# A change to a kernel

A Trainium2 kernel in raw Bass. Each change is traced through the code before it is run; then its result is given, and at the end why.

## The inputs

From the reference program:

~~~python
kernel_name = 'mk_gnn_resnorm_d4_gnn_r64_8df693'
~~~

The reference program's inputs, by name, type and shape:

~~~text
x: float32 [100000, 64]
src: int32 [25000]
dst: int32 [25000]
edge_attr_16: float32 [25000, 16]
edge_weight: float32 [25000]
L0_gnn_W1: float32 [64, 80]
L0_gnn_W2: float32 [64, 64]
L0_gnn_attn: float32 [128]
L0_gnn_bias: float32 [64]
L1_gnn_W_phys: float32 [64, 64]
L1_gnn_W_neur: float32 [64, 64]
L1_gnn_att_w: float32 [128]
L1_gnn_channel_fusion: float32 []
L1_gnn_mlp_w1: float32 [128, 64]
L1_gnn_mlp_b1: float32 [128]
L1_gnn_mlp_w2: float32 [64, 128]
L1_gnn_mlp_b2: float32 [64]
L1_gnn_ln1_g: float32 [64]
L1_gnn_ln1_b: float32 [64]
L1_gnn_ln2_g: float32 [64]
L1_gnn_ln2_b: float32 [64]
L2_gnn_W: float32 [64, 64]
L2_gnn_b: float32 [64]
~~~

## The kernel

This version passes the check below. Parts that the changes do not touch are left out, as marked.

~~~python
import concourse.bass as bass
from concourse import mybir
from contextlib import ExitStack
fp32 = mybir.dt.float32
i32 = mybir.dt.int32
ALU = mybir.AluOpType
ACT = mybir.ActivationFunctionType
AX = mybir.AxisListType
def gnn_resnorm_kernel(nc, x, src, dst, edge_attr, edge_weight, W1, W2, attn, bias0, W_phys, W_neur, att_w,
                       fusion, mlp_w1, mlp_b1, mlp_w2, mlp_b2, ln1_g, ln1_b, ln2_g, ln2_b, L2_W, L2_b, out):
    N, D = x.shape
    E, DE = edge_attr.shape
    HID = mlp_w1.shape[0]
    P = 125
    TC = E // P
    GC = 8
    NG = TC // GC
    Q = GC // 2
    EW = Q * P
    QB = TC // 2
    GE = GC * P
    NB = 1024
    NBLK = -(-N // NB)
    RW = 136
    NL = 3
    EPS = 1e-5
# ... lines 27 to 34 left out
    GROUPS = range(NG)
    def dram(name, shape):
        return nc.dram_tensor(name, shape, fp32).ap()
# ... lines 38 to 41 left out
    x0tab, x2tab, x2none, x3tab = (dram(n, (r, D)) for n, r in (("x0tab", E + 1), ("x2tab", E), ("x2none", E), ("x3tab", E)))
    stab = dram("stab", (E, RW))
    carried = [dram(f"carried{l}", (2, TC, w * D)) for l, w in enumerate((1, 2, 1, 1))]
    ctx = ExitStack()
    with ctx:
# ... lines 47 to 49 left out
        def S(name):
            if name not in names:
                names[name] = ctx.enter_context(nc.semaphore(name))
            return names[name]
# ... lines 54 to 56 left out
        rr = u[:, :].rearrange("p (t w) -> p t w", w=RW)
        rdst, rsrc, rmisc = rr[:, :, 0:D], rr[:, :, D:2 * D], rr[:, :, 2 * D:RW]
        MASKS = 16
        FIRST_MASKED = (2 * TC * D - MASKS * 256 - TC * D) // (GC * D)
# ... lines 61 to 68 stand in the diff
        b_x1, b_h, b_s = ([sb(f"{n}{l}", [128, 512]) for l in LANES] for n in ("b_x1", "b_h", "b_s"))
        b_gl = [sb(f"b_gl{l}", [128, 1024]) for l in LANES]
        e_a, e_b, e_c, e_d, q_a, q_b = (sb(n, [128, 512]) for n in ("e_a", "e_b", "e_c", "e_d", "q_a", "q_b"))
        ring = [e_b, e_c, e_d]
        ea_t = [q_a[:, 0:128], q_a[:, 128:256]]
# ... lines 74 to 101 left out
        w_e = sb("w_e", [128, Q, 128])
        wef = w_e[0:1, :, :].rearrange("p q c -> p (q c)")
        prow, rowbuf = wef[:, 0:2 * TC].rearrange("p (f c) -> p f c", f=2), hwf[0:1, 0:TC + 1]
        sdot, vsum, rs_c = (sb(n, [P, 2, GC]) for n in ("sdot", "vsum", "rs_c"))
        r5c = sb("r5c", [P, TC])
        r6c = r5c
# ... lines 108 to 115 left out
        B0, G1, LB1, G2, LB2, MB2, MB1, L2B, FUS, EPSV, EPS2, CB0, CR, CT, C2, HB1, FUN = range(17)
        rowc = sb("rowc", [128, 4, D])
        R_ATT0, R_ATT1, R_B0, R_C2 = range(4)
# ... lines 119 to 122 left out
        pA, pB, pAB = ([bank(2 * l) for l in LANES], [bank(2 * l + 1) for l in LANES], [bank(2 * l, 2) for l in LANES])
        e0, e1 = bank(6), bank(7)
        def col(v, n=128):
            return vec[0:n, v:v + 1]
        def bc(a, d):
            return a.unsqueeze(2).broadcast_to((a.shape[0], a.shape[1], d))
        def t3(a, c=GC):
            return a.rearrange("p (c d) -> p c d", c=c)
        def row8(r):
            return rowc[0:P, r, :].unsqueeze(1).broadcast_to((P, GC, D))
        def grp(a, g):
            return a[:, g * GC:g * GC + GC]
        def play(*programs):
            at = [(next(p), j) for j, p in enumerate(programs)]
# ... lines 137 to 147 left out
        def unit(key, rank, text, after=(), **deps):
            steps = []
            for part in text.split(";"):
                name, eng, us, *rest = part.split()
                mark = {c: [r[1:] for r in rest if r[0] == c] for c in "+-<"}
                prev = mark["<"][0].split(",") if mark["<"] else [steps[-1][0]] if steps else []
                steps.append((name, eng, float(us), mark["+"], mark["-"], [(key, p, 0.0) for p in prev] + list(deps.get(name, ()))))
            steps[0][5].extend(after)
            units[key] = dict(rank=rank, steps={s_[0]: s_ for s_ in steps})
            order.append(key)
        MLP = ("w1 pe 1.3;gelu act 1.1;w2 pe 2.1;sq3 act .7;j3 pe 1.2;r3 act .7;mt dve .75;d pe 1.2;v dve .75;sq4 act .65;"
# ... lines 159 to 164 stand in the diff
            unit(("u2", g), 0, "t pool 12.2", [(("u2", g - 1) if g else ("u1", NG - 1), "t", 0)])
            p = [(("l0", g - 1), k, 0) for k in ("f", "fl", "s")] if g else [None] * 3
            unit(("l0", g), 2, "xt pe .5 +e0;xc act .6 -e0;et pe .4 +e0;ec act .35 -e0;f pe 2.2 +e1;fc act .6 -e1;fl dve .75;"
                 "s pe 1 +e0;out dve .2 -e0", [(("u1", g), "t", LANDED)], **(dict(xc=p[:1], fc=p[1:2], fl=p[2:]) if g else {}))
            unit(("l0d", g), 2, "a dve .75;b dve 1.45", [(("u2", g), "t", LANDED)] + ([(("l0d", g - 1), "b", 0)] if g else []))
# ... lines 170 to 177 left out
        def ends_unit(layer, after, **deps):
            us = .3 * GC if layer == 1 else .27 * GC
            both = " +e1" if layer == 1 else ""
            unit(("lay", layer), 0, ";".join(f"b{g} pe {us}" + (" +e0" + both if g == 0 else "") for g in GROUPS) +
                 ";scan dve {} -e0{};t pe 1 +e1;copy dve .5 -e1".format(4.5 if layer == 1 else 2.3, both.replace("+", "-")), after, **deps)
        ends_unit(0, [(("sm", 0), "wc", 0)])
        CARRIED = 3.5
# ... lines 185 to 194 stand in the diff
                after = list(after) + [(two, done, 0)]
                deps.setdefault("same", []).append((two, done, EDGES_IN))
            if layer != 1:
                one = ("main", n - 1)
                if g:
                    deps.setdefault("copy", []).append((one, "rows", 0))
            unit(("dst", g) if layer == 1 else ("main", n), 1, text, after, **deps)
# ... lines 202 to 218 left out
        for g in GROUPS:
# ... lines 220 to 224 left out
            unit(("rl", g), 0, "t sp 1.8", [(("rl", g - 1), "t", 0)] if g else [(("u4", NG - 1), "t", 2.5), (("prep2", 1), "d", 0)])
            unit(("u5", g), 0, "t pool 12.6", [(("u5", g - 1), "t", 0) if g else (("u4", NG - 1), "t", STORED)] +
                 [(("rl", g // 5 * 5 + 4), "t", 3.5)])
        unit(("l2w", 0), 0, "t dve 2.2", [(("rl", NG - 1), "t", 3.5), (("prep2", 1), "d", 0)])
        ends_unit(2, [(("l2w", 0), "t", 0)])
# ... lines 230 to 241 stand in the diff
                 ([(("dense", NBLK - 1 - k), "out", STORED) for k in range(3)] if g == 0 else []))
        ends_unit(3, [(("u6", 0), "t", LANDED), (("l3w", 0), "t", 0)], **{f"b{g}": [(("u6", g), "t", LANDED)] for g in GROUPS if g})
        for g in GROUPS:
# ... lines 245 to 251 left out
        for n in range(NBLK):
            unit(("dense", n), 2, "t pe .5 +lane;u act|dve .75;c pe 1.2;sq act .6;j pe 1.2;r act 1.3;h dve 1.45;" + MLP +
                 "sq5 act .75;j5 pe 1.2;r5 act .7 -lane;o dve .75;rows pe .5;out act|dve .7", [(("dense", n - 1), "t", 0)] if n else ())
        def in_turn(kind, first, last, only=None):
            for n in range(first + 1, last):
# ... lines 257 to 263 stand in the diff
            in_turn("main", layer * NG, layer * NG + NG)
        BUSY = ((IX["sort1"], IX["join"], 2.4), (IX["join"], IX["sort2"], 1.8), (IX["sort2"], IX["end"], 2.2))
        TABLES = {"gelu": 1, "g": 1, "exp": 2, "r": 3, "r3": 3, "r4": 3, "r5": 3, "rs": 3, "rst": 3}
# ... lines 267 to 285 left out
        def make_plan():
# ... lines 287 to 293 left out
            table = [3]
# ... lines 295 to 396 left out
        at, jobs = make_plan()
# ... lines 398 to 409 left out
        def stepped(ins):
            steps[0] += 1
            ins.then_inc(S("dve_step"), 1)
            return steps[0]
        def settled(dve):
            dve.wait_ge(S("dve_step"), steps[0])
# ... lines 416 to 440 left out
        def mlp_act(act, h, l, m, c, w):
# ... lines 442 to 446 left out
            nc.scalar.activation(b_gl[l][:, :].rearrange("p (b f) -> p b f", b=2)[:, :, 0:w],
                                 pAB[l].rearrange("p (b f) -> p b f", b=2)[:, :, 0:w], ACT.Gelu,
                                 bias=col(HB1)).then_inc(S(f"mlp_gelu{l}"), 1)
# ... lines 450 to 477 left out
        def dense_pe(pe, l, m, t, n):
# ... lines 479 to 492 left out
            nc.tensor.matmul(pA[l], blk_c[:, :], b_h[l][:, :], start=True, stop=True).then_inc(S(f"head_c{l}"), 1)
            yield t["j"]
            pe.wait_ge(S(f"squares{l}"), c + 1)
            nc.tensor.matmul(pB[l], blk_j[:, :], b_s[l][:, :], start=True, stop=True).then_inc(S(f"means{l}"), 1)
# ... lines 497 to 499 left out
            nc.tensor.matmul(pB[l], blk_j[:, :], b_s[l][:, :], start=True, stop=True).then_inc(S(f"means{l}"), 1)
# ... lines 501 to 503 left out
        def dense_act(act, l, m, t, n):
            c, o = squares_before(l, m), on["dense", n]
            if o["u"] == "act":
# ... lines 507 to 510 left out
                nc.scalar.activation(b_h[l][:, :], pB[l], ACT.Identity, bias=col(B0)).then_inc(S(f"head_u{l}"), 1)
            yield t["sq"]
            act.wait_ge(S(f"head_c{l}"), before(l, m, dense=1) + 1)
            nc.scalar.activation(b_s[l][:, :], pA[l], ACT.Square).then_inc(S(f"squares{l}"), 1)
# ... lines 515 to 517 left out
            nc.scalar.activation(b_gl[l][:, 512:1024], pB[l], ACT.Abs_reciprocal_sqrt, bias=col(EPS2),
                                 scale=1.0 + EPS).then_inc(S(f"rstds{l}"), 1)
# ... lines 520 to 522 left out
            nc.scalar.activation(b_s[l][:, :], b_h[l][:, :], ACT.Square, bias=col(C2)).then_inc(S(f"squares{l}"), 1)
            yield t["r5"]
            act.wait_ge(S(f"means{l}"), c + 4)
            nc.scalar.activation(b_s[l][:, :], pB[l], ACT.Abs_reciprocal_sqrt, bias=col(EPS2),
                                 scale=1.0 + EPS).then_inc(S(f"rstds{l}"), 1)
            if o["out"] == "act":
                yield t["out"]
                act.wait_ge(S(f"rows_ps{l}"), m + 1)
                nc.scalar.activation(b_gl[l][:, 0:512], pA[l], ACT.Identity).then_inc(S(f"rows_out{l}"), 1)
        def dense_dve(dve, l, m, t, n):
            c, o = squares_before(l, m), on["dense", n]
            if o["u"] == "dve":
# ... lines 535 to 538 left out
                nc.vector.tensor_scalar(b_h[l][:, :], pB[l], col(B0), None, ALU.add).then_inc(S(f"head_u{l}"), 1)
# ... lines 540 to 542 left out
            nc.vector.tensor_tensor(b_x1[l][:, :], pA[l], b_s[l][:, :], ALU.mult).then_inc(S(f"mlp_dve{l}"), 1)
# ... lines 544 to 548 left out
            if o["out"] == "dve":
                yield t["out"]
                dve.wait_ge(S(f"rows_ps{l}"), m + 1)
                nc.vector.tensor_copy(b_gl[l][:, 0:512], pA[l]).then_inc(S(f"rows_out{l}"), 1)
# ... lines 553 to 569 left out
        def src_pe(pe, l, m, t, g):
# ... lines 571 to 585 left out
            nc.tensor.matmul(pB[l][:, 0:EW], blk_j[:, :], b_s[l][:, 0:EW], start=True, stop=True).then_inc(S(f"means{l}"), 1)
# ... lines 587 to 590 left out
        def src_act(act, l, m, t, g):
# ... lines 592 to 597 left out
            nc.scalar.activation(b_s[l][:, 0:EW], pB[l][:, 0:EW], ACT.Square).then_inc(S(f"squares{l}"), 1)
# ... lines 599 to 602 left out
            if o["out"] == "act":
                yield t["out"]
                act.wait_ge(S(f"rows_ps{l}"), m + 1)
                nc.scalar.activation(b_gl[l][0:P, 0:512], pA[l][0:P, :], ACT.Identity).then_inc(S(f"rows_out{l}"), 1)
        def src_dve(dve, l, m, t, g):
# ... lines 608 to 610 left out
            nc.vector.tensor_copy(grp(score, g), pA[l][0:P, 0:GC]).then_inc(S("src_scores"), 1)
# ... lines 612 to 614 left out
            if o["out"] == "dve":
                yield t["out"]
                dve.wait_ge(S(f"rows_ps{l}"), m + 1)
                nc.vector.tensor_copy(b_gl[l][0:P, 0:512], pA[l][0:P, :]).then_inc(S(f"rows_out{l}"), 1)
        def table(t, g):
            return t[g * GE:g * GE + GE, :].rearrange("(p k) d -> p (k d)", p=P)
        def table3(t, g):
            return t[g * GE:g * GE + GE, :].rearrange("(p k) d -> p k d", p=P)
        CUT = 120
        def in_two(sp, o, a, s):
            sp.dma_start(o[0:CUT], a[0:CUT]).then_inc(s, 16)
            sp.dma_start(o[CUT:P], a[CUT:P]).then_inc(s, 16)
        def src_sp(sp, l, m, t, g):
            yield t["out"] + 1
            sp.wait_ge(S(f"rows_out{l}"), m + 1)
            sp.dma_start(table(x2none, g), b_gl[l][0:P, 0:512]).then_inc(S(f"rows_st{l}"), 16)
        def dst_pe(pe, l, m, t, g):
# ... lines 632 to 636 left out
            for q in range(Q):
                last_t = nc.tensor.transpose(pB[l][:, P * q:P * q + P], xd[0:P, GC * g + 2 * q:GC * g + 2 * q + 2, :],
                                             ident[0:P, 0:P])
            last_t.then_inc(S(f"head_t{l}"), 1)
            yield t["a"]
# ... lines 642 to 652 stand in the diff
            for h in range(2):
                last_o = nc.tensor.matmul(pA[l][64 * h:64 * h + 64, 0:EW], wpn[:, :], b_gl[l][:, 512 * h:512 * h + EW],
                                          start=True, stop=True)
            last_o.then_inc(S(f"dst_pe{l}"), 1)
            yield t["c"]
            pe.wait_ge(S(f"dst_act{l}"), 3 * before(l, m, dst=1) + 3)
            nc.tensor.matmul(pA[l][:, 0:EW], blk_c[:, :], b_x1[l][:, 0:EW], start=True, stop=False)
            nc.tensor.matmul(pA[l][:, 0:EW], blk_c[:, :], b_h[l][:, 0:EW], start=False, stop=True).then_inc(S(f"dst_pe{l}"), 1)
            yield t["j"]
            pe.wait_ge(S(f"squares{l}"), c + 1)
            nc.tensor.matmul(pB[l][:, 0:EW], blk_j[:, :], b_s[l][:, 0:EW], start=True, stop=True).then_inc(S(f"means{l}"), 1)
# ... lines 664 to 667 left out
        def dst_act(act, l, m, t, g):
# ... lines 669 to 673 left out
            nc.scalar.activation(b_x1[l][:, 0:EW], pB[l][:, 0:EW], ACT.Identity).then_inc(S(f"dst_act{l}"), 1)
            yield t["ag"]
            act.wait_ge(S("summed"), NG + g + 1)
            act.wait_ge(S(f"rows_st{l}"), 16 * before(l, m, dense=1, src=1))
            nc.scalar.activation(b_gl[l][:, :].rearrange("p (b f) -> p b f", b=2)[:, :, 0:EW],
                                 pAB[l].rearrange("p (b f) -> p b f", b=2)[:, :, 0:EW],
                                 ACT.Identity).then_inc(S(f"dst_act{l}"), 1)
            yield t["g"]
            act.wait_ge(S(f"dst_pe{l}"), 2 * d + 1)
            nc.scalar.activation(b_h[l][:, 0:EW], pA[l][:, 0:EW], ACT.Gelu).then_inc(S(f"dst_act{l}"), 1)
            yield t["sq"]
            act.wait_ge(S(f"dst_pe{l}"), 2 * d + 2)
            nc.scalar.activation(b_s[l][:, 0:EW], pA[l][:, 0:EW], ACT.Square).then_inc(S(f"squares{l}"), 1)
            yield t["r"]
            act.wait_ge(S(f"means{l}"), c + 1)
            rstd(l, EW).then_inc(S(f"rstds{l}"), 1)
            yield from mlp_act(act, t, l, m, c + 1, EW)
# ... lines 691 to 699 stand in the diff
            same_of(dve, n, vcd, g)
            yield t["h"]
            dve.wait_ge(S(f"rstds{l}"), c + 1)
            nc.vector.scalar_tensor_tensor(b_h[l][:, 0:EW], pA[l][:, 0:EW], col(G1), b_s[l][:, 0:EW], ALU.mult,
# ... lines 704 to 707 left out
            if g >= 2:
                dve.wait_ge(S(f"placed{g % 2}"), 128 * (g // 2))
                dve.wait_ge(S("x2_st"), 32 * (g - 1))
# ... lines 711 to 715 left out
            nc.vector.tensor_copy(r[:, :, 0:D], t3(pA[l][0:P, :])).then_inc(S(f"rows_out{l}"), 1)
        def dst_sp(sp, l, m, t, g):
            yield max(t["x"], at["src", g]["out"] + 5, at["u4", g - 2]["t"] + 14.5 if g >= 2 else 0)
            r = rec[g % 2][0:P, :].rearrange("p (c w) -> p c w", w=RW)
            if g >= 2:
                sp.wait_ge(S(f"placed{g % 2}"), 128 * (g // 2))
# ... lines 722 to 725 left out
            sp.wait_ge(S(f"rows_out{l}"), m + 1)
            if g:
                sp.wait_ge(S("x2_st"), 32 * g)
            in_two(sp, table3(x2tab, g), r[:, :, 0:D], S("x2_st"))
# ... lines 730 to 761 stand in the diff
            return n if n < NG else n - NG
        def main_pe(pe, n, t):
            layer = n // NG
            yield t["sum"]
            sum_pe(pe, n, t["sum"])
            yield t["rows"]
            pe.wait_ge(S("e0_free"), use("e0", t["sum"]) + 1)
            pe.wait_ge(S("e1_free"), use("e1", t["rows"]))
# ... lines 770 to 776 left out
        def main_act(act, n, t):
            k = n if n < NG else n - NG
            yield t["copy"]
            act.wait_ge(S("summed"), n + 1)
            if k:
                act.wait_ge(S("agg_rows"), k)
            nc.scalar.activation(e_a[:, 0:EW], e0[:, 0:EW], ACT.Identity).then_inc(S("e0_free"), 1)
# ... lines 784 to 809 left out
        def l0_act(act, t, g):
# ... lines 811 to 814 left out
            nc.scalar.activation(e_a[:, 0:EW], e0[:, 0:EW], ACT.Identity).then_inc(S("e0_free"), 1)
            yield t["ec"]
            act.wait_ge(S("l0_et"), g + 1)
            nc.scalar.activation(e_b[:, 0:P], e0[:, 0:P], ACT.Identity).then_inc(S("e0_free"), 1)
# ... lines 819 to 822 left out
            nc.scalar.activation(e_c[:, 0:EW], e1[:, 0:EW], ACT.Identity).then_inc(S("e1_free"), 1)
        def l0_dve(dve, t, g):
# ... lines 825 to 828 left out
            nc.vector.scalar_tensor_tensor(e_d[:, 0:EW], e_c[:, 0:EW], 0.01, e_c[:, 0:EW], ALU.mult, ALU.max).then_inc(
# ... lines 830 to 832 left out
            nc.vector.tensor_copy(grp(score, g), e0[0:P, 0:GC]).then_inc(S("e0_free"), 1)
# ... lines 834 to 841 left out
        def dot_row(dve, a, scratch, r, g):
            k = stepped(nc.vector.tensor_tensor(t3(scratch[0:P, :]), a, row8(r), ALU.mult))
            dve.wait_ge(S("dve_step"), k)
            dotted[0] = stepped(nc.vector.tensor_reduce(grp(r5c, g), t3(scratch[0:P, :]), AX.X, ALU.add))
        dotted = [0]
        def l0d_dve(dve, t, g):
# ... lines 848 to 850 left out
            dve.wait_ge(S("dve_step"), dotted[0])
            k = stepped(nc.vector.scalar_tensor_tensor(t3(q_b[0:P, :]), a, 0.01, a, ALU.mult, ALU.max))
            yield t["b"]
            dve.wait_ge(S("dve_step"), k)
            dot_row(dve, t3(q_b[0:P, :]), q_b, R_ATT0, g)
        def main0_dve(dve, n, t):
# ... lines 857 to 863 left out
            if g >= 2:
                dve.wait_ge(S(f"x0_st{g % 2}"), 32 * (g // 2))
            a0 = (e_b, e_c)[g % 2]
            nc.vector.tensor_tensor(t3(a0[0:P, :]), t3(e1[0:P, :]), row8(R_B0), ALU.add).then_inc(S("e1_free"), 1)
            yield t["add"]
            dve.wait_ge(S("e1_free"), use("e1", t["rows"]) + 1)
            a = xd[0:P, GC * g:GC * g + GC, :]
            nc.vector.tensor_tensor(a, a, t3(a0[0:P, :]), ALU.add).then_inc(S("xd_sum"), 1)
        def main0_sp(sp, n, t):
            yield t["out"] + 1
            sp.wait_ge(S("e1_free"), use("e1", t["rows"]) + 1)
            in_two(sp, table(x0tab, n), (e_b, e_c)[n % 2][0:P, :], S(f"x0_st{n % 2}"))
        def centre_dve(dve, a, j, sem, g):
            nc.vector.tensor_reduce(sdot[:, j, :], a, AX.X, ALU.add).then_inc(S(sem), 1)
            dve.wait_ge(S(sem), 2 * g + 1)
            nc.vector.scalar_tensor_tensor(a, bc(sdot[:, j, :], D), -1.0 / D, a, ALU.mult, ALU.add).then_inc(S(sem), 1)
        def xd1_dve(dve, t, g):
# ... lines 881 to 885 left out
            dve.wait_ge(S("dst_sq"), g + 1)
            nc.vector.tensor_reduce(vsum[:, 0, :], t3(q_b[0:P, :]), AX.X, ALU.add).then_inc(S("dst_var"), 1)
            yield t["mul"]
            dve.wait_ge(S("dst_rstd"), g + 1)
            nc.vector.tensor_tensor(a, a, bc(rs_c[:, 0, :], D), ALU.mult).then_inc(S("x1_dst"), 1)
# ... lines 891 to 893 left out
        def xd1_act(act, t, g):
            yield t["sq"]
            act.wait_ge(S("dst_centred"), 2 * g + 2)
            nc.scalar.activation(q_b[0:P, :], xd[0:P, GC * g:GC * g + GC, :].rearrange("p c d -> p (c d)"),
                                 ACT.Square).then_inc(S("dst_sq"), 1)
            yield t["rs"]
            act.wait_ge(S("dst_var"), g + 1)
            nc.scalar.activation(rs_c[:, 0, :], vsum[:, 0, :], ACT.Abs_reciprocal_sqrt, bias=col(EPSV, P),
                                 scale=1.0 / D).then_inc(S("dst_rstd"), 1)
        def x1s_dve(dve, t, g):
# ... lines 904 to 906 left out
            nc.vector.tensor_tensor(a, a, t3(ring[g % 3][0:P, :]), ALU.add).then_inc(S("xs_sum"), 1)
# ... lines 908 to 911 left out
            dve.wait_ge(S("src_sq"), g + 1)
            nc.vector.tensor_reduce(vsum[:, 1, :], t3(q_a[0:P, :]), AX.X, ALU.add).then_inc(S("src_var"), 1)
            yield t["mul"]
            dve.wait_ge(S("src_rstd"), g + 1)
            nc.vector.tensor_tensor(a, a, bc(rs_c[:, 1, :], D), ALU.mult).then_inc(S("x1_src"), 1)
        def x1s_act(act, t, g):
            yield t["sq"]
            act.wait_ge(S("src_centred"), 2 * g + 2)
# ... lines 920 to 925 left out
            nc.scalar.activation(rs_c[:, 1, :], vsum[:, 1, :], ACT.Abs_reciprocal_sqrt, bias=col(EPSV, P),
                                 scale=1.0 / D).then_inc(S("src_rstd"), 1)
# ... lines 928 to 1045 left out
        def softmax_dve(dve, t, m):
# ... lines 1047 to 1083 left out
            for h in range(2):
                ins = nc.vector.scalar_tensor_tensor(br3(m1)[:, h, :], br3(head_pen)[:, h, :] if m == 0 else br3(head_pen)[:, h, :],
# ... lines 1086 to 1096 left out
            for h in range(2):
                ins = nc.vector.scalar_tensor_tensor(br3(m2)[:, h, :], br3(tail_pen)[:, h, :], carry_b[:, h:h + 1],
# ... lines 1099 to 1112 left out
            for h in range(2):
                ins = nc.vector.scalar_tensor_tensor(br3(m1)[:, h, :], br3(head)[:, h, :], carry_b[:, h:h + 1], br3(m1)[:, h, :],
# ... lines 1115 to 1126 left out
            for h in range(2):
                ins = nc.vector.scalar_tensor_tensor(br3(m1)[:, h, :], br3(tailf)[:, h, :], carry_b[:, h:h + 1], br3(m1)[:, h, :],
# ... lines 1129 to 1193 left out
        def carry_dve(dve, t, layer):
# ... lines 1195 to 1204 left out
            for w in range(nw):
# ... lines 1206 to 1209 left out
                for n, (i, j) in enumerate(halves):
# ... lines 1211 to 1213 left out
                    dve.wait_ge(S("dve_step"), stepped(ins))
                for n, (i, j) in reversed(list(enumerate(halves))):
# ... lines 1216 to 1219 left out
                    dve.wait_ge(S("dve_step"), stepped(ins))
                nc.vector.tensor_tensor(f_[0:D, TC * w:TC * w + TC], q_a[0:D, o:o + TC], rflags[:, CONT, :], ALU.mult)
                ins = nc.vector.tensor_tensor(b_[0:D, TC * w:TC * w + TC], q_b[0:D, o + 1:o + 1 + TC], rflags[:, CONTN, :], ALU.mult)
# ... lines 1223 to 1238 left out
        def l2w_dve(dve, t):
# ... lines 1240 to 1245 left out
            dve.wait_ge(S("dve_step"), stepped(nc.vector.tensor_tensor(disd[:, :], diss[:, :], rmisc[0:P, :, 1], ALU.mult)))
# ... lines 1247 to 1253 left out
        def rload_sp(sp, t, g):
            yield t["t"]
            if g == 0:
                for j in range(2):
                    sp.wait_ge(S(f"placed{j}"), 128 * ((NG + 1 - j) // 2))
# ... lines 1259 to 1286 stand in the diff
            yield t["v"]
            dve.wait_ge(S("src_sq"), NG + g + 1)
# ... lines 1289 to 1302 stand in the diff
                act.wait_ge(S("x3_none"), g)
# ... lines 1304 to 1321 stand in the diff
            dve.wait_ge(S("x3_none"), g + 1)
            dve.wait_ge(*ringed(NG + g - 3))
            nc.vector.tensor_tensor(t3(ring[(NG + g) % 3][0:P, :]), rdst[0:P, GC * g:GC * g + GC, :], bc(grp(r6c, g), D),
                                    ALU.mult).then_inc(S("final_rows"), 1)
        def main3_dve(dve, n, t):
            g = n - 3 * NG
            slot = NG + g
            yield t["msg"]
            message(dve, n, rdst, rmisc[0:P, :, 0], g)
            yield t["same"]
            same_of(dve, n, vcs, g)
# ... lines 1333 to 1338 stand in the diff
            nc.vector.tensor_reduce(vsum[:, 1, :], t3(ring[(NG + slot) % 3][0:P, :]), AX.X, ALU.add).then_inc(S("src_var"), 1)
            yield t["fin"]
            dve.wait_ge(S("src_rstd"), NG + slot + 1)
            nc.vector.tensor_tensor(t3(ring[(NG + slot) % 3][0:P, :]), uu, bc(rs_c[:, 1, :], D), ALU.mult).then_inc(S("final_rows"), 1)
        def main3_act(act, n, t):
            g = n - 3 * NG
            slot = NG + g
            yield t["sq"]
            act.wait_ge(S("e1_free"), use("e1", t["rows"]) + 1)
            act.wait_ge(*ringed(NG + slot - 3))
            nc.scalar.activation(ring[(NG + slot) % 3][0:P, :], (q_a, q_b)[g % 2][0:P, :], ACT.Square).then_inc(S("src_sq"), 1)
            yield t["rs"]
            act.wait_ge(S("src_var"), NG + slot + 1)
            nc.scalar.activation(rs_c[:, 1, :], vsum[:, 1, :], ACT.Abs_reciprocal_sqrt, bias=col(EPSV, P),
                                 scale=1.0 / D).then_inc(S("src_rstd"), 1)
# ... lines 1354 to 1382 left out
        def index_sp(sp):
# ... lines 1384 to 1392 left out
            sp.dma_start(d[:, 0:128], dst[0:FLAT // 2].rearrange("(p f) -> p f", f=128)).then_inc(S("ix_in"), 16)
            sp.dma_start(d[0:rows_, 128:256], dst[FLAT // 2:FLAT // 2 + rows_ * 128].rearrange("(p f) -> p f", f=128)).then_inc(
                S("ix_in"), 16)
            sp.dma_start(d[rows_:rows_ + 1, 128:128 + over - rows_ * 128],
                         dst[FLAT // 2 + rows_ * 128:E].rearrange("(o f) -> o f", o=1)).then_inc(S("ix_in"), 16)
            sp.dma_start(sc_b.bitcast(i32).rearrange("q (h p) -> q h p", h=2), src.rearrange("(h q p) -> q h p", h=2, q=QB)).then_inc(
                S("src_in"), 16)
            sp.dma_start(br3(q_b[0:QB, 0:2 * P]), edge_weight.rearrange("(h q p) -> q h p", h=2, q=QB)).then_inc(S("src_in"), 16)
# ... lines 1401 to 1438 left out
        def index_dve(dve):
# ... lines 1440 to 1449 left out
            def ready():
                dve.wait_ge(S("dve_step"), step[0])
# ... lines 1452 to 1779 left out
        def prep2_act(act, t, k):
# ... lines 1781 to 1783 left out
            nc.scalar.activation(a, a, ACT.Abs_reciprocal_sqrt).then_inc(S("prep2_rs"), 1)
        def prep2_dve(dve, t, k):
            step = [0]
            def own(ins):
                step[0] = stepped(ins)
                dve.wait_ge(S("dve_step"), step[0])
            deg, rs, fin = (q_a[0:QB, 0:2 * P], q_b[0:QB, 0:2 * P], q_a[0:QB, 2 * P:4 * P]) if k == 0 else (None, None, q_b[0:QB, 0:2 * P])
            yield t["a"]
            dve.wait_ge(S("prep2_in"), (64, 96)[k])
            if k == 0:
                nc.vector.tensor_scalar(rs, deg, 1.0, None, ALU.max).then_inc(S("prep2_deg"), 1)
# ... lines 1795 to 1822 left out
        def prep2_pe(pe, t, k):
            fin = (q_a[0:QB, 2 * P:4 * P], q_b[0:QB, 0:2 * P])[k]
# ... lines 1825 to 1847 left out
        def srcix_dve(dve):
            yield T_SRC_IX
            dve.wait_ge(S("src_in"), 32)
            nc.vector.tensor_copy(q_a[0:QB, 0:2 * P], sc_b.bitcast(i32)).then_inc(S("src_f"), 1)
# ... lines 1852 to 1854 left out
            nc.vector.tensor_copy(ew[:, :], e1[0:P, TC:2 * TC]).then_inc(S("e1_free"), 1)
        MAIN = ([(g, at["main", g]) for g in GROUPS], [(n, at["main", n]) for n in range(2 * NG, 3 * NG)],
                [(n, at["main", n]) for n in range(3 * NG, 4 * NG)])
# ... lines 1858 to 1864 stand in the diff
            return [dict(dense=dense, src=src_, dst=dst_)[kind](eng, l, m, t, n)
                    for l in LANES for m, (t, kind, n) in enumerate(lane_jobs[l])]
        VECS = ((B0, bias0), (G1, ln1_g), (LB1, ln1_b), (G2, ln2_g), (LB2, ln2_b), (MB2, mlp_b2), (L2B, L2_b))
# ... lines 1868 to 1897 left out
        def setup_pe(pe):
# ... lines 1899 to 1914 left out
            nc.tensor.matmul(pB[1][:, 4:5], wt[0:D, W1T, :], vec[0:D, LB1:LB1 + 1], start=True, stop=True).then_inc(S("setup_ps"), 1)
        def setup_act(act):
            yield 37
            act.wait_ge(S("loaded"), LOADED)
            nc.scalar.activation(col(FUN), col(FUS), ACT.Sigmoid).then_inc(S("fusion"), 1)
        def setup_dve(dve):
            yield 40
            dve.wait_ge(S("setup_ps"), 1)
            nc.vector.tensor_copy(w1e_t[0:DE, :], pB[0][0:DE, 64:128]).then_inc(S("w1e_t"), 1)
# ... lines 1924 to 1940 left out
        def setup_sp(sp):
            yield 41
            sp.wait_ge(S("w1e_t"), 1)
            for c in range(GC):
                sp.dma_start(w_e[DE * c:DE * c + DE, c // 2, 64 * (c % 2):64 * (c % 2) + 64], w1e_t[0:DE, :]).then_inc(
# ... lines 1946 to 1949 left out
        def signs_dve(dve):
            step = [0]
            def own(ins):
                step[0] = stepped(ins)
                dve.wait_ge(S("dve_step"), step[0])
# ... lines 1955 to 1981 left out
        def _(pool):
# ... lines 1983 to 1990 left out
            def at(ap):
                return bass.IndirectOffsetOnAxis(ap=ap, axis=0)
            def gather(o, tab, ix, s, rows_n=None):
                kw = {} if rows_n is None else dict(bounds_check=rows_n - 1, oob_is_err=False)
                pool.indirect_dma_start(out=o, out_offset=None, in_=tab, in_offset=at(ix), **kw).then_inc(s, 16)
# ... lines 1996 to 2015 left out
            for k in range(2):
                pool.wait_ge(S(f"x0_st{k}"), 32 * ((NG + 1 - k) // 2))
# ... lines 2018 to 2028 left out
            for g in GROUPS:
# ... lines 2030 to 2033 left out
                for k in range(GC):
                    scatter(stab, E, rank_i[:, GC * g + k:GC * g + k + 1], rec[g % 2][0:P, RW * k:RW * k + RW], S(f"placed{g % 2}"))
            pool.wait_ge(S("x2_st"), 32 * NG)
            for g in GROUPS:
                pool.wait_ge(S(f"r_in{g // 5}"), 160)
                pool.wait_ge(*gathered(2, g - 2))
# ... lines 2040 to 2050 stand in the diff
            for l in LANES:
                pool.wait_ge(S(f"rows_st{l}"), 16 * before(l, len(lane_jobs[l]), dense=1, src=1))
            for n in range(2 * NG):
                pool.wait_ge(S("final_rows"), n + 1)
# ... lines 2055 to 2072 left out
        def _(act):
            setup_loads(act)
            act_programs = [setup_act(act)] + lanes(act, dense_act, src_act, dst_act)
            act_programs += [l0_act(act, at["l0", g], g) for g in GROUPS]
            act_programs += [softmax_act(act, at["sm", m], m) for m in range(2)]
# ... lines 2078 to 2084 stand in the diff
            nc.vector.memset(sfl.bitcast(i32), -1)
            nc.vector.memset(dfl.bitcast(i32), N)
            nc.vector.memset(wbd, 0.0)
            nc.vector.memset(att[:, :, :], 0.0)
# ... lines 2089 to 2096 left out
            dve.wait_ge(S("dve_step"), stepped(dve.drain()))
            nc.vector.memset(blk_j[0:64, 0:64], 1.0 / D)
            nc.vector.memset(blk_j[64:128, 64:128], 1.0 / D)
            dve.wait_ge(S("dve_step"), stepped(dve.drain()))
            dve.wait_ge(S("pool_c"), 2)
            nc.vector.tensor_tensor(blk_c[:, :], ident[:, :], blk_j[:, :], ALU.subtract).then_inc(S("consts"), 1)
            dve_programs = [srcix_dve(dve), signs_dve(dve), setup_dve(dve), index_dve(dve)]
            dve_programs += [prep_dve(dve, at["prep", k], k, (vcd, vcs)[k]) for k in range(2)]
            dve_programs += lanes(dve, dense_dve, src_dve, dst_dve)
            dve_programs += [l0_dve(dve, at["l0", g], g) for g in GROUPS] + [l0d_dve(dve, at["l0d", g], g) for g in GROUPS]
            dve_programs += [softmax_dve(dve, at["sm", m], m) for m in range(2)]
            dve_programs += [carry_dve(dve, at["lay", layer], layer) for layer in range(4)]
            dve_programs += [prep2_dve(dve, at["prep2", k], k) for k in range(2)]
# ... lines 2110 to 2116 stand in the diff
        'L1_gnn_W_phys', 'L1_gnn_W_neur', 'L1_gnn_att_w', 'L1_gnn_channel_fusion', 'L1_gnn_mlp_w1', 'L1_gnn_mlp_b1',
        'L1_gnn_mlp_w2', 'L1_gnn_mlp_b2', 'L1_gnn_ln1_g', 'L1_gnn_ln1_b', 'L1_gnn_ln2_g', 'L1_gnn_ln2_b', 'L2_gnn_W',
        'L2_gnn_b']
def kernel(**inputs):
# ... lines 2121 to 2126 left out
    for name in _INS:
# ... lines 2128 to 2131 left out
        args.append(nc.dram_tensor(f"in_{name}_dram", a.shape, _mybir.dt.from_np(a.dtype), kind="ExternalInput").ap())
    shape = inputs["x"].shape
    args.append(nc.dram_tensor("out_0_dram", shape, _mybir.dt.float32, kind="ExternalOutput").ap())
# ... lines 2135 to 2137 left out
~~~

## The check

Each version is built for the chip and then run in the instruction-level simulator with its race detector on. The run must end, and the outputs must be finite and agree with the reference within bounds. A version can fail by a data race, a semaphore race, a deadlock, NaN or inf, wrong values, a read of memory that it has not written, or a refusal by the build. The simulator fills memory that was never written with NaN and refuses most reads of bytes that still belong to an earlier tile. The race detector takes semaphore waits and drains, with what follows from them, as order. Queue order serves between TensorE's matmuls and transposes, except in the row-tile case below; on another engine it does not order a compute instruction's write after an earlier compute instruction's read, whatever the distance. It also counts as data races, when nothing orders them, two engines on one PSUM bank and 32-partition quadrant, reads included; two matmuls from different row tiles of one tiling mode into one bank and quadrant; and two Pool instructions in which different Q7 cores both read or both write the same 16 partitions, the cores being counted from each operand's start partition. A wait on an engine's compute instruction covers its earlier compute instructions. Most reads of SBUF or PSUM bytes last written under another tensor's name are refused, padding included.

## Change 1, to the kernel above

~~~diff
--- before.py
+++ after.py
@@ -61,8 +61,9 @@
         masks = u[:, 2 * TC * D - MASKS * 256:2 * TC * D].rearrange("p (m c) -> p m c", m=MASKS)
         tail = u[:, 2 * TC * D:TC * RW]
         wk = sb("wk", [128, 2 * GE + 2 * GC * 2 * D + 2 * GC * RW])
-        sr = [wk[:, GE * j:GE * j + GE] for j in range(2)]
-        msg = [wk[:, 2 * GE + 1024 * j:2 * GE + 1024 * j + 1024] for j in range(2)]
+        SPARE = 2 * GE + 2048
+        sr = [wk[:, GE * j:GE * j + GE] for j in range(2)] + [wk[:, SPARE:SPARE + GE]]
+        msg = [wk[:, 2 * GE + 1024 * j:2 * GE + 1024 * j + 1024] for j in range(2)] + [wk[:, SPARE + GE:SPARE + GE + 1024]]
         rec = [wk[:, 2 * GE + 2048 + GC * RW * j:2 * GE + 2048 + GC * RW * (j + 1)] for j in range(2)]
         w_ = [wk[:, 512 * j:512 * j + 512] for j in range(12)]
         LANES = range(NL)
@@ -159,6 +160,7 @@
                "j4 pe 1.2;r4 act .7{};x2 dve .7;")
         LAST_MLP = MLP.format(" -lane")
         MLP = MLP.format("")
+        NONE = 2
         LANDED, STORED, EDGES_IN = 1.8, 4.5, 5.0
         for g in GROUPS:
             unit(("u1", g), 0, "t pool 12.2", [(("u1", g - 1), "t", 0)] if g else ())
@@ -185,10 +187,16 @@
         MAIN_A = "msg dve .7;same dve 1.2;"
         MAIN_B = "sum pe 1.8 +e0;copy act .6 -e0;rows pe 1.1 +e1;"
         PREP2 = "a dve 1.8;rs act .5;b dve .5;p pe 2.4 +e0 +e1;c dve 1.6 -e0 -e1;q pe .5 +e0;d dve .4 -e0"
+        slot, held_by, turn = [], [], []
+        for n in range(4 * NG):
+            last_use = {k: max([j for j in range(n) if slot[j] == k], default=None) for k in range(2 if n // NG == 1 else 3)}
+            k = min(last_use, key=lambda j: -1 if last_use[j] is None else last_use[j])
+            slot.append(k)
+            held_by.append(last_use[k])
+            turn.append(slot.count(k))
         def sums_unit(n, text, after, **deps):
-            before_ = {0: ("main", n - 2), 1: ("dst", n - NG - 2), 2: ("main", n - 2), 3: ("main", n - 2)}
             layer, g = n // NG, n % NG
-            two = None if n < 2 else ("dst", n - NG - 2) if NG + 2 <= n < 2 * NG + 2 else ("main", n - 2)
+            two = None if held_by[n] is None else ("dst", held_by[n] - NG) if held_by[n] // NG == 1 else ("main", held_by[n])
             done = "a" if two and two[0] == "dst" else "sum"
             deps = {k: list(v) for k, v in deps.items()}
             if two:
@@ -230,12 +238,14 @@
         unit(("l3w", 0), 0, "t dve .8", [(("lay", 2), "scan", 0)])
         for g in GROUPS:
             n = 2 * NG + g
-            sums_unit(n, MAIN_A + "cen dve .75;sum pe 1.8 +e0 <same;sqd act .65 <cen;copy act .6 -e0 <sum;rows pe 1.1 +e1;var dve .7 <sqd;"
-                      "rst act .6;nrm dve 1.4;out dve 1.4 -e1 <rows,nrm;sq act .65;v dve .7;rs act .3;fin dve .75",
-                      [(("lay", 2), "copy", CARRIED if g == 0 else 0)], out=[(("u5", g), "t", LANDED)],
-                      **({k: [(("main", n - 1), p, 0)] for k, p in (("sqd", "var"), ("rst", "nrm"), ("sq", "v"), ("rs", "fin"))} if g else {}))
-            unit(("u6", g), 0, "t pool 12.6", [(("u6", g - 1), "t", 0)] if g else
-                 [(("u5", NG - 1), "t", 0)] + [(("main", 3 * NG - 1), "fin", STORED)])
+            sums_unit(n, MAIN_A + MAIN_B + "out dve 1.4 -e1;sq act .65;v dve .7;rs act .3;fin dve .75;keep act .65",
+                      [(("lay", 2), "copy", CARRIED if g == 0 else 0)], out=[(("u5", g), "t", LANDED)] +
+                      ([(("main", n - 2), "keep", STORED)] if g >= 2 else []),
+                      **({k: [(("main", n - 1), p, 0)] for k, p in (("sq", "keep"), ("rs", "fin"))} if g else {}))
+            unit(("none", g), NONE, "cen dve .75;sqd act .65;var dve .7;rst act .6;nrm dve 1.4", [(("main", n), "msg", 0)],
+                 **({k: [(("none", g - 1), p, 0)] for k, p in (("sqd", "var"), ("rst", "nrm"))} if g else {}))
+            unit(("u6", g), 0, "t pool 12.6", [(("none", g), "nrm", 0), (("u6", g - 1), "t", 0)] if g else
+                 [(("none", g), "nrm", 0), (("u5", NG - 1), "t", 0)] + [(("main", 3 * NG - 1), "fin", STORED)])
             unit(("only", g), 1, "t dve .75", [(("u6", g), "t", LANDED)] + ([(("u7", g - 3), "t", 2.5)] if g >= 3 else []) +
                  ([(("only", g - 1), "t", 0)] if g else []))
             unit(("u7", g), 0, "t pool 12", [(("u7", g - 1), "t", 0) if g else (("u6", NG - 1), "t", 0), (("only", g), "t", 0)] +
@@ -257,7 +267,7 @@
                 steps, prev = units[kind, n]["steps"], units[kind, n - 1]["steps"]
                 for name in only or steps:
                     steps[name][5].append(((kind, n - 1), name, 0))
-        for kind in ("l0", "l0d", "xd1", "x1s", "only"):
+        for kind in ("l0", "l0d", "xd1", "x1s", "none", "only"):
             in_turn(kind, 0, NG)
         in_turn("dst", 0, NG, ("msg", "same", "a", "out"))
         for layer in (0, 2, 3):
@@ -642,11 +652,11 @@
             if m:
                 pe.wait_ge(S(f"rows_out{l}"), m)
             pe.wait_ge(S("made"), n + 1)
-            pe.wait_ge(S(f"edges_in{n % 2}"), 32 * (n // 2 + 1))
+            pe.wait_ge(*edges_in(n))
             pe.wait_ge(S(f"dst_act{l}"), 3 * before(l, m, dst=1) + 1)
             for k in range(GC):
-                last_a = nc.tensor.matmul((pA, pB)[k % 2][l][:, P * (k // 2):P * (k // 2) + P], msg[n % 2][0:P + 2, 128 * k:128 * k + 128],
-                                          sr[n % 2][0:P + 2, P * k:P * k + P], start=True, stop=True)
+                last_a = nc.tensor.matmul((pA, pB)[k % 2][l][:, P * (k // 2):P * (k // 2) + P], msg[slot[n]][0:P + 2, 128 * k:128 * k + 128],
+                                          sr[slot[n]][0:P + 2, P * k:P * k + P], start=True, stop=True)
             last_a.then_inc(S("summed"), 1)
             yield t["o"]
             pe.wait_ge(S(f"dst_act{l}"), 3 * before(l, m, dst=1) + 2)
@@ -691,9 +701,8 @@
         def dst_dve(dve, l, m, t, g):
             c, n = squares_before(l, m), NG + g
             yield t["msg"]
-            if n >= 2:
-                dve.wait_ge(S("summed"), n - 1)
-            mv = msg[n % 2][0:P, :].rearrange("p (c w d) -> p c w d", c=GC, w=2)
+            dve.wait_ge(S("summed"), held_by[n] + 1)
+            mv = msg[slot[n]][0:P, :].rearrange("p (c w d) -> p c w d", c=GC, w=2)
             nc.vector.tensor_tensor(mv[:, :, 0, :], xs[0:P, GC * g:GC * g + GC, :], bc(grp(alpha[:, 0, :], g), D), ALU.mult)
             nc.vector.tensor_tensor(mv[:, :, 1, :], xs[0:P, GC * g:GC * g + GC, :], bc(grp(alpha[:, 1, :], g), D), ALU.mult)
             yield t["same"]
@@ -730,32 +739,41 @@
         def edges_sp(sp, n, lst, t):
             yield t
             layer, g, w = n // NG, n % NG, carried[n // NG].shape[2] // D
-            if n >= 2:
-                sp.wait_ge(S("summed"), n - 1)
+            if held_by[n] is not None:
+                sp.wait_ge(S("summed"), held_by[n] + 1)
             else:
                 sp.wait_ge(S("index_out"), 1)
-            sp.dma_start(sr[n % 2][:, :], lst[1 + g * GE:1 + g * GE + GE].rearrange("(o f) -> o f", o=1).broadcast_to(
-                (128, GE))).then_inc(S(f"edges_in{n % 2}"), 16)
+            if layer == 2 and slot[n] == 2 and held_by[n] < NG:
+                sp.wait_ge(S("carried_st"), 32 * (layer + 1))
+                for j in range(2):
+                    sp.wait_ge(S(f"placed{j}"), 128 * ((NG + 1 - j) // 2))
+                sp.wait_ge(S("x2_st"), 32 * NG)
+            if layer == 3 and slot[n] == 2 and held_by[n] < 3 * NG:
+                sp.wait_ge(S("carried_st"), 32 * (layer + 1))
+            sp.dma_start(sr[slot[n]][:, :], lst[1 + g * GE:1 + g * GE + GE].rearrange("(o f) -> o f", o=1).broadcast_to(
+                (128, GE))).then_inc(S(f"edges_in{slot[n]}"), 16)
             sp.wait_ge(S("carried_st"), 32 * (layer + 1))
-            sp.dma_start(msg[n % 2][P:P + 2, 0:GC * w * D], carried[layer][:, g * GC:g * GC + GC, :].rearrange(
-                "f c d -> f (c d)")).then_inc(S(f"edges_in{n % 2}"), 16)
+            sp.dma_start(msg[slot[n]][P:P + 2, 0:GC * w * D], carried[layer][:, g * GC:g * GC + GC, :].rearrange(
+                "f c d -> f (c d)")).then_inc(S(f"edges_in{slot[n]}"), 16)
+        def edges_in(n):
+            return S(f"edges_in{slot[n]}"), 32 * turn[n]
         def same_of(dve, n, vc, g):
-            dve.wait_ge(S(f"edges_in{n % 2}"), 32 * (n // 2 + 1))
-            nc.vector.tensor_tensor(t3(sr[n % 2][0:P + 2, :]), t3(sr[n % 2][0:P + 2, :]), bc(grp(vc[0:P + 2, :], g), P),
+            dve.wait_ge(*edges_in(n))
+            nc.vector.tensor_tensor(t3(sr[slot[n]][0:P + 2, :]), t3(sr[slot[n]][0:P + 2, :]), bc(grp(vc[0:P + 2, :], g), P),
                                     ALU.is_equal).then_inc(S("made"), 1)
         def message(dve, n, a, wgt, g):
-            if n >= 2:
-                dve.wait_ge(S("summed"), n - 1)
+            if held_by[n] is not None:
+                dve.wait_ge(S("summed"), held_by[n] + 1)
             else:
                 dve.wait_ge(S("index_out"), 1)
-            nc.vector.tensor_tensor(t3(msg[n % 2][0:P, 0:512]), a[0:P, GC * g:GC * g + GC, :], bc(grp(wgt, g), D), ALU.mult)
+            nc.vector.tensor_tensor(t3(msg[slot[n]][0:P, 0:512]), a[0:P, GC * g:GC * g + GC, :], bc(grp(wgt, g), D), ALU.mult)
         def sum_pe(pe, n, t):
             pe.wait_ge(S("made"), n + 1)
-            pe.wait_ge(S(f"edges_in{n % 2}"), 32 * (n // 2 + 1))
+            pe.wait_ge(*edges_in(n))
             pe.wait_ge(S("e0_free"), use("e0", t))
             for k in range(GC):
                 last_a = nc.tensor.matmul(e0[64 * (k % 2):64 * (k % 2) + 64, P * (k // 2):P * (k // 2) + P],
-                                          msg[n % 2][0:P + 2, D * k:D * k + D], sr[n % 2][0:P + 2, P * k:P * k + P],
+                                          msg[slot[n]][0:P + 2, D * k:D * k + D], sr[slot[n]][0:P + 2, P * k:P * k + P],
                                           start=True, stop=True)
             last_a.then_inc(S("summed"), 1)
         def sums_before(n):
@@ -1259,28 +1277,21 @@
                 sp.wait_ge(S("summed"), 2 * NG)
                 sp.wait_ge(S("prep2_done"), 2)
             in_two(sp, rr[0:P, GC * g:GC * g + GC, :].rearrange("p k w -> p (k w)"), table(stab, g), S(f"r_in{g // 5}"))
+        def x3_stored(g):
+            return S(f"x0_st{g % 2}"), 32 * ((NG + 1 - g % 2) // 2 + g // 2 + 1)
         def main2_dve(dve, n, t):
             g = n - 2 * NG
             yield t["msg"]
             message(dve, n, rdst, disd, g)
             yield t["same"]
             same_of(dve, n, vcs, g)
-            a = rdst[0:P, GC * g:GC * g + GC, :]
-            yield t["cen"]
-            nc.vector.tensor_tensor(a, a, row8(R_C2), ALU.add).then_inc(S("dst_centred"), 1)
-            yield t["var"]
-            dve.wait_ge(S("dst_sq"), NG + g + 1)
-            nc.vector.tensor_reduce(vsum[:, 0, :], t3(e_d[0:P, :]), AX.X, ALU.add).then_inc(S("dst_var"), 1)
-            yield t["nrm"]
-            dve.wait_ge(S("dst_rstd"), NG + g + 1)
-            k = stepped(nc.vector.reciprocal(sdot[:, 0, :], rs_c[:, 0, :]))
-            nc.vector.tensor_tensor(a, a, bc(rs_c[:, 0, :], D), ALU.mult).then_inc(S("x3_none"), 1)
-            dve.wait_ge(S("dve_step"), k)
-            nc.vector.tensor_tensor(grp(r6c, g), sdot[:, 0, :], grp(r6c, g), ALU.mult)
             yield t["out"]
             dve.wait_ge(S("agg_rows"), n - NG + 1)
             dve.wait_ge(*gathered(2, g))
             uu = t3((q_a, q_b)[g % 2][0:P, :])
+            if g >= 2:
+                dve.wait_ge(S("x3_kept"), g - 1)
+                dve.wait_ge(*x3_stored(g - 2))
             nc.vector.tensor_tensor(uu, t3(e1[0:P, :]), rsrc[0:P, GC * g:GC * g + GC, :], ALU.add).then_inc(S("e1_free"), 1)
             dve.wait_ge(S("e1_free"), use("e1", t["rows"]) + 1)
             nc.vector.tensor_tensor(uu, uu, row8(R_C2), ALU.add).then_inc(S("src_centred"), 1)
@@ -1289,14 +1300,39 @@
             nc.vector.tensor_reduce(vsum[:, 1, :], t3(ring[g % 2][0:P, :]), AX.X, ALU.add).then_inc(S("src_var"), 1)
             yield t["fin"]
             dve.wait_ge(S("src_rstd"), NG + g + 1)
-            nc.vector.tensor_tensor(rsrc[0:P, GC * g:GC * g + GC, :], uu, bc(rs_c[:, 1, :], D), ALU.mult).then_inc(S("x3_src"), 1)
+            nc.vector.tensor_tensor(uu, uu, bc(rs_c[:, 1, :], D), ALU.mult).then_inc(S("x3_src"), 1)
         def main2_act(act, n, t):
             g = n - 2 * NG
+            yield t["sq"]
+            act.wait_ge(S("src_centred"), 2 * NG + g + 1)
+            nc.scalar.activation(ring[g % 2][0:P, :], (q_a, q_b)[g % 2][0:P, :], ACT.Square).then_inc(S("src_sq"), 1)
+            yield t["rs"]
+            act.wait_ge(S("src_var"), NG + g + 1)
+            nc.scalar.activation(rs_c[:, 1, :], vsum[:, 1, :], ACT.Abs_reciprocal_sqrt, bias=col(EPSV, P),
+                                 scale=1.0 / D).then_inc(S("src_rstd"), 1)
+            yield t["keep"]
+            act.wait_ge(S("x3_src"), g + 1)
+            nc.scalar.activation(rsrc[0:P, GC * g:GC * g + GC, :], t3((q_a, q_b)[g % 2][0:P, :]), ACT.Identity).then_inc(S("x3_kept"), 1)
+        squared = w_e[0:P, :, :].rearrange("p q (h d) -> p (q h) d", h=2)
+        def none_dve(dve, t, g):
+            a = rdst[0:P, GC * g:GC * g + GC, :]
+            yield t["cen"]
+            nc.vector.tensor_tensor(a, a, row8(R_C2), ALU.add).then_inc(S("dst_centred"), 1)
+            yield t["var"]
+            dve.wait_ge(S("dst_sq"), NG + g + 1)
+            nc.vector.tensor_reduce(vsum[:, 0, :], squared, AX.X, ALU.add).then_inc(S("dst_var"), 1)
+            yield t["nrm"]
+            dve.wait_ge(S("dst_rstd"), NG + g + 1)
+            k = stepped(nc.vector.reciprocal(sdot[:, 0, :], rs_c[:, 0, :]))
+            nc.vector.tensor_tensor(a, a, bc(rs_c[:, 0, :], D), ALU.mult).then_inc(S("x3_none"), 1)
+            dve.wait_ge(S("dve_step"), k)
+            nc.vector.tensor_tensor(grp(r6c, g), sdot[:, 0, :], grp(r6c, g), ALU.mult)
+        def none_act(act, t, g):
             yield t["sqd"]
             act.wait_ge(S("dst_centred"), 2 * NG + g + 1)
             if g:
                 act.wait_ge(S("dst_var"), NG + g)
-            nc.scalar.activation(t3(e_d[0:P, :]), rdst[0:P, GC * g:GC * g + GC, :], ACT.Square).then_inc(S("dst_sq"), 1)
+            nc.scalar.activation(squared, rdst[0:P, GC * g:GC * g + GC, :], ACT.Square).then_inc(S("dst_sq"), 1)
             yield t["rst"]
             act.wait_ge(S("dst_var"), NG + g + 1)
             if g:
@@ -1304,18 +1340,11 @@
             nc.scalar.activation(rs_c[:, 0, :], vsum[:, 0, :], ACT.Abs_reciprocal_sqrt, bias=col(EPSV, P), scale=1.0 / D)
             nc.scalar.activation(grp(r6c, g), vsum[:, 0, :], ACT.Abs_reciprocal_sqrt, bias=col(EPS2, P),
                                  scale=(1.0 + EPS) / D).then_inc(S("dst_rstd"), 1)
-            yield t["sq"]
-            act.wait_ge(S("src_centred"), 2 * NG + g + 1)
-            nc.scalar.activation(ring[g % 2][0:P, :], (q_a, q_b)[g % 2][0:P, :], ACT.Square).then_inc(S("src_sq"), 1)
-            yield t["rs"]
-            act.wait_ge(S("src_var"), NG + g + 1)
-            nc.scalar.activation(rs_c[:, 1, :], vsum[:, 1, :], ACT.Abs_reciprocal_sqrt, bias=col(EPSV, P),
-                                 scale=1.0 / D).then_inc(S("src_rstd"), 1)
         def main2_sp(sp, n, t):
             g = n - 2 * NG
             yield t["fin"] + 1
             sp.wait_ge(S("x3_src"), g + 1)
-            in_two(sp, table3(x3tab, g), rsrc[0:P, GC * g:GC * g + GC, :], S("x3_st"))
+            in_two(sp, table(x3tab, g), (q_a, q_b)[g % 2][0:P, :], x3_stored(g)[0])
         def only_dve(dve, t, g):
             yield t["t"]
             dve.wait_ge(*gathered(3, g))
@@ -1333,6 +1362,10 @@
             yield t["out"]
             dve.wait_ge(S("agg_rows"), n - NG + 1)
             uu = t3((q_a, q_b)[g % 2][0:P, :])
+            if g == 0:
+                dve.wait_ge(S("x3_kept"), NG)
+                for k in range(2):
+                    dve.wait_ge(*x3_stored(NG - 1 - k))
             nc.vector.tensor_tensor(uu, t3(e1[0:P, :]), rsrc[0:P, GC * g:GC * g + GC, :], ALU.add).then_inc(S("e1_free"), 1)
             yield t["v"]
             dve.wait_ge(S("src_sq"), NG + slot + 1)
@@ -1858,7 +1891,7 @@
         def edges_time(n):
             def summed_at(k):
                 return at["dst", k - NG]["a"] if NG <= k < 2 * NG else at["main", k]["sum"]
-            return max(summed_at(n - 2) + 2.6 if n >= 2 else 0, at["lay", n // NG]["copy"] + 1.8)
+            return max(summed_at(held_by[n]) + 2.6 if held_by[n] is not None else 0, at["lay", n // NG]["copy"] + 1.8)
         EDGES = [(n, edges_time(n)) for n in range(4 * NG)]
         LISTS = ((0, T_PREP - 8), (1, at["lay", 1]["scan"] + 4.8))
         def lanes(eng, dense, src_, dst_):
@@ -2040,11 +2073,12 @@
                 pool.sem_inc(S("pool_turn"))
                 for b in range(GC * g, GC * g + GC):
                     gather(rsrc[0:P, b, :], x2tab, dps_i[:, b:b + 1], gathered(2, g)[0], E)
-            pool.wait_ge(S("x3_st"), 32 * NG)
-            pool.wait_ge(S("x3_none"), NG)
+            for k in range(2):
+                pool.wait_ge(*x3_stored(NG - 1 - k))
             pool.wait_ge(S("s_index"), 1)
             for g in GROUPS:
                 pool.wait_ge(*gathered(3, g - 2))
+                pool.wait_ge(S("x3_none"), g + 1)
                 pool.sem_inc(S("pool_turn"))
                 for b in range(GC * g, GC * g + GC):
                     gather(rdst[0:P, b, :], x3tab, spos_i[:, b:b + 1], gathered(3, g)[0], E)
@@ -2078,7 +2112,7 @@
             act_programs += [prep2_act(act, at["prep2", k], k) for k in range(2)]
             act_programs += [main_act(act, n, t0) for part in MAIN for n, t0 in part]
             act_programs += [xd1_act(act, at["xd1", g], g) for g in GROUPS] + [x1s_act(act, at["x1s", g], g) for g in GROUPS]
-            act_programs += [main2_act(act, n, t0) for n, t0 in MAIN[1]] + [main3_act(act, n, t0) for n, t0 in MAIN[2]]
+            act_programs += [main2_act(act, n, t0) for n, t0 in MAIN[1]] + [none_act(act, at["none", g], g) for g in GROUPS] + [main3_act(act, n, t0) for n, t0 in MAIN[2]]
             play(*act_programs)
         @block.vector
         def _(dve):
@@ -2110,7 +2144,8 @@
             dve_programs += [main0_dve(dve, n, t0) for n, t0 in MAIN[0]]
             dve_programs += [xd1_dve(dve, at["xd1", g], g) for g in GROUPS] + [x1s_dve(dve, at["x1s", g], g) for g in GROUPS]
             dve_programs += [l2w_dve(dve, at["l2w", 0]), l3w_dve(dve, at["l3w", 0])]
-            dve_programs += [main2_dve(dve, n, t0) for n, t0 in MAIN[1]] + [only_dve(dve, at["only", g], g) for g in GROUPS]
+            dve_programs += [main2_dve(dve, n, t0) for n, t0 in MAIN[1]] + [none_dve(dve, at["none", g], g) for g in GROUPS]
+            dve_programs += [only_dve(dve, at["only", g], g) for g in GROUPS]
             dve_programs += [main3_dve(dve, n, t0) for n, t0 in MAIN[2]]
             play(*dve_programs)
 _INS = ['x', 'src', 'dst', 'edge_attr_16', 'edge_weight', 'L0_gnn_W1', 'L0_gnn_W2', 'L0_gnn_attn', 'L0_gnn_bias',
~~~

### Trace

1. Hunks in order.
   - Memory: third `sr` and `msg` entries cut from `wk` at `SPARE`.
   - Planner: `NONE = 2`; `slot`, `held_by`, `turn` replace `n % 2`; main 2 is split, with a new `none` unit and a new `keep` step; `in_turn` gets `none`.
   - `dst_pe`, `dst_dve`: slots by table.
   - `edges_sp`, `same_of`, `message`, `sum_pe`: slots by table, with extra SP waits (`placed`, `x2_st`, `carried_st`) for slot 2.
   - `main2_dve`/`main2_act`: x3 rows stay in `q_a`/`q_b`, `keep` copies them to `rsrc`, squares go to `w_e`, and `x3_st` becomes reused `x0_st0`/`x0_st1`.
   - `main3_dve`: waits at g = 0. `edges_time`, the Pool waits and the program lists follow.

2. Sizes. GC = 8, P = 125, so GE = 1000. D = 64 and RW = 136, with NG = 10 (`r_in{g // 5}` at 160 is five groups of 32). `wk` has 2000 + 2048 + 2176 = 6224 columns. SPARE = 4048, so `sr[2]` = 4048:5048 and `msg[2]` = 5048:6072. Both stay in bounds and no space is added. `rec[0]` = 4048:5136 and `rec[1]` = 5136:6224, so slot 2 lies on both records. `w_[7]` to `w_[11]` lie there too.

3. Slot table by hand.
   - Layer 0: n = 0..9 take 0,1,2,0,1,2,0,1,2,0.
   - Layer 1 has two slots. n = 10 sees {0:9, 1:7}: slot 1, held 7. n = 11: slot 0, held 9. Then they alternate, ending 18 in slot 1 and 19 in slot 0.
   - Layer 2: n = 20 sees {0:19, 1:18, 2:8}: slot 2, held 8. n = 21: slot 1, held 18. n = 22: slot 0, held 19. n = 23: slot 2, held 20. n = 29: slot 2.
   - Layer 3: n = 30 slot 1, n = 31 slot 0, n = 32 slot 2 held 29.

   `turn` counts uses after the append, so n = 20 is slot 2's fourth use (2, 5, 8, 20) and waits for 128. Each use adds 2 × 16, so the counts agree. Each refill waits for `summed` of the previous holder, whose PE reads follow the wait on both DMAs, so a semaphore is never shared by two refills in flight.

4. Do layer 1's records overwrite slot 2 while layer 0 still reads it? Its last reader is n = 8. `dst_dve` writes a record after PE work of n = 10, which comes after `summed` has been taken through main 9. The SP load at g = 0 follows stored src rows, which depend on gathers from `x0tab`, and Pool takes `x0_st` for all groups first. That needs every main 0 output, so it closes on `pool.wait_ge(S(f"x0_st{k}"), 32 * ((NG + 1 - k) // 2))`.

5. The opposite direction: does layer 2 fill slot 2 after every reader of the records? There are two kinds of reader: Pool scatters (`placed`) and the SP stores `in_two(sp, table3(x2tab, g), r[:, :, 0:D], S("x2_st"))`. For the SP fill, `edges_sp` at n = 20 meets layer == 2, slot 2, held 8 < 10. It waits for `carried_st`, both `placed` and `x2_st` ≥ 320 before its DMAs. That writer is closed.

6. The second writer of slot 2 is DVE, in `message` at n = 20. Its only wait is `dve.wait_ge(S("summed"), held_by[n] + 1)`, i.e. 9. It then writes `msg[2][0:P, 0:512]` = columns 5048:5560. Store 9 reads `rec[1]` columns 5136:5200, 5272:5336, 5408:5472, 5544:5608 and so on, on partitions 0 to 124. These are the same bytes.

7. Is store 9 ordered before that write by another path?
   - DVE's own record waits: `dve.wait_ge(S("x2_st"), 32 * (g - 1))` at g = 9 gives 256, covering stores 0 to 7.
   - SP at g = 9 waits `x2_st` ≥ 288, covering store 8, then issues store 9.
   - `rload_sp` at g = 0 waits for both `placed`, `summed` 20 and `prep2_done` 2, with no `x2_st`. The `r_in` completions DVE needs for `rdst` therefore carry the scatters but no wait for store 9. The Trainium skill's DMA page says completion is not FIFO per issuing engine and that the completion semaphore is the ordering available.
   - Pool takes `x2_st` at 320 only after the scatter loop, so `placed` does not carry that wait. The gathers behind it reach DVE through `gathered(2, g)` in the later `out` step.
   - `same_of` takes `edges_in2` ≥ 128, which would carry SP's `x2_st` wait, but it comes after `message` on the same engine.

   The unseen lines of `l2w_dve`, `carry_dve` and the scatter loop's head could hold a further wait; nothing printed supplies one.

8. The same gap at n = 32. SP waits for `carried_st` 128 before filling slot 2, while `message` waits only for `summed` 30. Whether the carry staging lies in that region is in left-out lines, so this stays open. Likewise for n = 2, where the fill of `sr[2]` waits only for `index_out` and any softmax use of `w_[7..11]` is unseen.

9. x3 stores. `x3_stored(g)` gives 32 · (5 + g // 2 + 1) on `x0_st{g % 2}`: 192 for g = 0 and 1, 320 for g = 8 and 9. Layer 0 leaves 160. Rewriting `q_a` at g = 2 waits for `x3_kept` ≥ 1 and store 0, so only one store per semaphore is pending. `main3_dve` at g = 0 waits for `x3_kept` 10 and both last stores. Pool waits for both finals before gathering. `table(x3tab, g)` gives each partition 8 rows of 64 contiguous values, the same order as `table3`. Closed.

10. The none chain. `squared` is a [125, 8, 64] view of `w_e`, written whole by ACT after `dst_centred`; DVE reads it after `dst_sq`, and the next write waits for `dst_var`. The `message` read of `rdst` group g precedes `cen` on DVE through the plan, before the in-place update. Pool overwrites group g only after `x3_none` ≥ g + 1. The operands are SBUF and legal for both engines.

11. Weighing. The main finding is the DVE write of `msg[2]` at n = 20 against the `x2_st` store of record 9, ordered by no printed wait. The values would probably be right in time, since the store is long over, but the race detector judges by order. The forecast is a data race, with the left-out lines as the reservation.

Verdict before the run: it fails with a data race (chance of passing: 30 in 100).

### Result

The version failed with a data race.

~~~text
RaceCondition: Single-core race (core 0)
READ(vsum) without proper synchronization with prior op WRITE(vsum) which is DVE instruction #2522, but this READ is only synchronized with DVE instructions through #2521.
Prior Instruction I-23750 : DVE TensorReduce wait:S[dst_sq]>=31 out=[dt.float32@vsum_set:[[16, 125], [1, 8]]] in=[dt.float32@w_e_set:[[512, 125], [64, 8], [1, 64]]] op=AluOpType.add axis=AxisListType.X  update:S[dst_var]++1
Current Instruction I-17988 : ACT Activation wait:S[x3_none]>=4 out=[dt.float32@rs_c_set:[[16, 125], [1, 8]]] in=[dt.float32@vsum_set:[[16, 125], [1, 8]], dt.float32@vec_set+9:[[20, 125], [1, 1]], 0.015625, 0] func=ActivationFunctionType.Abs_reciprocal_sqrt 
~~~

## Trying a fix

The ACT read waits for `x3_none` >= 4, so it belongs to `rst` of group 4. The DVE reduce waits for `dst_sq` >= 31, which is `NG + g + 1`. The groups of five at `r_in{g // 5}` then fit NG = 25 and group 5, not step 1's NG = 10. So `var` of group 5 overwrote `vsum[:, 0, :]` before group 4 was read. Group 5's `sqd` needs only `var` of group 4, and `rst` of group 4 may come behind it. Splitting `none` from main 2 let the plan interleave these; step 10 missed it. The repair can put `var` after the previous `nrm`, which waits for `dst_rstd` and so covers both reads. Ordering after `rst` alone would leave the last `sdot` read exposed. In main 2 `vsum[:, 1, :]` is safe: `sq` follows the previous `keep`.

~~~diff
--- before.py
+++ after.py
@@ -244,5 +244,5 @@
                       **({k: [(("main", n - 1), p, 0)] for k, p in (("sq", "keep"), ("rs", "fin"))} if g else {}))
             unit(("none", g), NONE, "cen dve .75;sqd act .65;var dve .7;rst act .6;nrm dve 1.4", [(("main", n), "msg", 0)],
-                 **({k: [(("none", g - 1), p, 0)] for k, p in (("sqd", "var"), ("rst", "nrm"))} if g else {}))
+                 **({k: [(("none", g - 1), p, 0)] for k, p in (("sqd", "var"), ("var", "nrm"), ("rst", "nrm"))} if g else {}))
             unit(("u6", g), 0, "t pool 12.6", [(("none", g), "nrm", 0), (("u6", g - 1), "t", 0)] if g else
                  [(("none", g), "nrm", 0), (("u5", NG - 1), "t", 0)] + [(("main", 3 * NG - 1), "fin", STORED)])
~~~

With `nrm` of the previous group ahead of `var` on DVE, its `dst_rstd` wait orders both ACT reads before the overwrite, and `dst_var` then carries the last `sdot` read. The new edge points backwards by one group, so it closes no cycle, and it adds no semaphore count or space. The remaining risk is a later fault: left-out users of `w_e` through `prow`, or another order of the plan. A pass is somewhat more likely than not. Chance of passing: 62 in 100.

The patched version passed the check.

The run confirms that the plan edge removes the race; the patched version was not run on a chip. It cures the fault and gives up letting `var` run ahead of the previous `nrm`. Group 5's `sqd` does not need "only `var` of group 4": it also waits for its own `cen`. Ordering after `rst` alone "would leave" `sdot` exposed only if the plan put `nrm` later. A `dst_rstd` wait beside the reduce would state the order of `vsum` directly, but without the plan edge it would not cover the `sdot` read. The false "NG = 10" stands in step 2, not in step 1.

## Why change 1 failed

A single buffer may be refilled only after its last reader on the other engine has finished; a wait for the refill's own input does not show that unless the input's producer is a compute instruction that comes after that reader on the same engine, or was issued behind a wait or an explicit drain that covers that reader. The passing kernel had no direct wait here either: the plan likely put the previous `nrm`, with its `dst_rstd` wait, first. By the Trainium skill's architecture page, engines synchronize only through semaphores, so a chip could normalize one group with the next group's variances (not run).

The trace in hindsight. The forecast was right, but by a wrong cause: step 11 blames `msg[2]` against the `x2_st` store, while the message names `vsum`. Step 10 followed `squared` and never asked who guards `vsum`.

Step 2's "NG = 10" is false: 25. Hence step 3's "n = 20 is slot 2's fourth use" for 128 is false: n = 50 is the ninth, 288. Step 3's table falls with it from layer 1 on: n = 25 takes slot 1, held 22, and n = 75 takes slot 0.

Steps 4 to 8 repeat this. Slot 2's last layer 0 reader is n = 23, not 8. `message` at n = 50 waits for 24, not 9. The full `x2_st` count is 800, not 320, and `rload_sp` waits for `summed` 50, not 20. The last store is 24, from `rec[0]`, which shares only columns 5048:5064 with that write. The layer 3 case is n = 77, held 74, where `message` waits for 75, not 30.

Step 8's layer 3 gap stays open in the printed lines. `same_of` at n = 75 takes `edges_in`, whose second DMA SP issues after `carried_st` 128, but `in_turn` orders only steps of the same name, so whether the plan puts it ahead of `message` at n = 77 is not shown.

Step 9's "192 for g = 0 and 1" is 448 and 416, its "320 for g = 8 and 9" is 576 and 544, "Layer 0 leaves 160" is 416 and 384, and its `x3_kept` 10 is 25.

The patched version keeps the suspected `message` wait at n = 50 unchanged and was not flagged; what orders it is not printed. Steps 7 and 8 leaned on left-out lines.

To carry over. When a chain of steps is moved into its own lower-priority unit, check for each single-copy scratch buffer that the next group's write is ordered after the previous group's last read on the other engine, by a wait of its own or one that comes before it, and not only after its own input.
